# A change to a kernel

A Trainium2 kernel in raw Bass. Each change is traced through the code before it is run; then its result is given, and at the end why.

## The inputs

From the reference program:

~~~python
kernel_name = 'mk_decoder_postln_d2_seqx_r8_2ffb65'
~~~

The reference program's inputs, by name, type and shape:

~~~text
x: float32 [2, 256, 512]
ctx_4096: float32 [2, 512, 512]
mask_1x1xSxS2_ff0: float32 [1, 1, 256, 512]
L0_attn_wq: float32 [4096, 512]
L0_attn_wk: float32 [1024, 512]
L0_attn_wv: float32 [1024, 512]
L0_attn_wo: float32 [512, 4096]
L0_xattn_x1_scale: float32 [1]
L0_xattn_x1_zp: float32 [1]
L0_xattn_x2_scale: float32 [1]
L0_xattn_x2_zp: float32 [1]
L0_ffn_W_res: float32 [16, 512]
L0_ffn_W_pre: float32 [4, 512]
L0_ffn_W_post: float32 [4, 512]
L0_ffn_H_res_base: float32 [4, 4]
L0_ffn_H_pre_base: float32 [4]
L0_ffn_H_post_base: float32 [4]
L0_ffn_gate: float32 [1]
L0_ffn_W_branch: float32 [128, 128]
L1_attn_Wq: float32 [4096, 512]
L1_attn_Wk: float32 [1024, 512]
L1_attn_Wv: float32 [1024, 512]
L1_attn_Wo: float32 [512, 4096]
L1_attn_Wg: float32 [4096, 512]
L1_attn_Win: float32 [32, 512]
L1_attn_dt_bias: float32 [32]
L1_attn_A_log_bias: float32 [32]
L1_attn_gnorm_w: float32 [128]
L1_xattn_Wq: float32 [4096, 512]
L1_xattn_Wk: float32 [1024, 512]
L1_xattn_Wv: float32 [1024, 512]
L1_xattn_Wo: float32 [512, 4096]
L1_xattn_q_norm_w: float32 [128]
L1_xattn_k_norm_w: float32 [128]
L1_ffn_weight: float32 [512, 512]
L1_ffn_bias: float32 [512]
L1_ffn_lora_A: float32 [3, 16, 512]
L1_ffn_lora_B: float32 [3, 512, 16]
L1_ffn_lora_start_indices: int32 [4]
~~~

## The kernel

This version passes the check below. Parts that the changes do not touch are left out, as marked.

~~~python
from contextlib import ExitStack
import math
import concourse.bass as bass
from concourse import mybir
F32 = mybir.dt.float32
F32R = mybir.dt.float32r
BF16 = mybir.dt.bfloat16
I32 = mybir.dt.int32
ALU = mybir.AluOpType
ACT = mybir.ActivationFunctionType
AX = mybir.AxisListType
P = 128
B, L, D = 2, 256, 512
T = B * L
NT = T // P
KC = D // P
C = 512
CT = C // P
HD = 128
NG, GH = 8, 4
STEPS = GH * B
SCALE = 1.0 / math.sqrt(HD)
# ... lines 23 to 30 left out
def decoder_kernel(nc, a, out):
    sems = {}
    with ExitStack() as ctx:
# ... lines 34 to 37 left out
        def over(name, shape, host, skip=0):
            return nc.alloc_sbuf_tensor_at(name, shape, F32R, offset=address[host] + skip)
        def sem(name):
            if name not in sems:
                sems[name] = ctx.enter_context(nc.semaphore(name))
            return sems[name]
        def due(value):
            return not isinstance(value, int) or value > 0
        x = sb("x", [P, NT, D])
        xT = sb("xT", [P, KC, T])
        wq = [sb(f"wq{i}", [P, KC, GH * HD]) for i in range(2)]
        wkv = [sb(f"wkv{i}", [P, KC, 2 * HD]) for i in range(2)]
        wo = [sb(f"wo{i}", [P, GH, D]) for i in range(2)]
        wg = [sb(f"wg{i}", [P, KC, GH * HD]) for i in range(2)]
        qT = [sb(f"qT{i}", [P, GH, T]) for i in range(2)]
        kT = [sb(f"kT{i}", [P, B * C]) for i in range(2)]
        v = [sb(f"v{i}", [P, B * CT, HD]) for i in range(2)]
        attT = [sb(f"attT{i}", [P, GH, T]) for i in range(2)]
        tmp = [sb(f"tmp{i}", [P, T]) for i in range(8)]
# ... lines 57 to 60 left out
        identb = sb("identb", [P, P], BF16)
# ... lines 62 to 71 left out
        bank = [ctx.enter_context(nc.psum_tensor(f"bank{i}", [P, 512], F32)) for i in range(8)]
        q2 = sb("q2", [P, B * CT, D])
# ... lines 74 to 90 left out
        win = sb("win", [P, KC, NG * GH])
        hvec = sb("hvec", [NG * GH, 6])
        lower = sb("lower", [P, P])
        ones = sb("ones", [P, P])
# ... lines 95 to 98 left out
        qss = [sb(f"qss{i}", [P, 2, GH, NT]) for i in range(2)]
        loraA = sb("loraA", [P, KC, LORA * RANK])
        loraB = sb("loraB", [LORA * RANK + 1, D])
        low = sb("low", [64, T])
# ... lines 103 to 105 left out
        sig = [sb(f"sig{i}", [P, GH * HD]) for i in range(2)]
        ysq = sb("ysq", [P, 2, GH * HD], BF16)
# ... lines 108 to 122 left out
        def rope_psum_copies(eng, l, g, j, src):
# ... lines 124 to 126 left out
            if l == "l1":
                eng.activation(tmp[j % 2][:, :], src[:, :], ACT.Copy)
            eng.activation(tmp[2 + j % 2][0:64, :], src[64:128, :], ACT.Copy)
            eng.activation(tmp[2 + j % 2][64:128, :], src[0:64, :], ACT.Copy).then_inc(sem(f"{l}_unproj"), 1)
        def rope_sin_part(eng, l, g, j):
# ... lines 132 to 134 left out
            eng.tensor_tensor(halves(tmp[4 + j % 2]), halves(tmp[2 + j % 2]), per_batch(sin),
                              ALU.mult).then_inc(sem(f"{l}_sinp"), 1)
        def rope_cos_part(eng, l, g, j, src):
            eng.wait_ge(sem(f"{l}_unproj"), 5 * g + j + 1)
            eng.tensor_tensor(halves(tmp[j % 2]), halves(src), per_batch(cos),
                              ALU.mult).then_inc(sem(f"{l}_cosp"), 1)
        def rope_sum(eng, l, g, j, dst):
            if l == "l1":
                rope_cos_part(eng, l, g, j, tmp[j % 2])
            eng.wait_ge(sem(f"{l}_cosp"), 5 * g + j + 1)
            eng.wait_ge(sem(f"{l}_sinp"), 5 * g + j + 1)
            eng.tensor_tensor(dst, tmp[j % 2][:, :], tmp[4 + j % 2][:, :],
# ... lines 147 to 156 left out
        def split(pool, high, low, t, ready):
            one = ones[:, 0:1].broadcast_to([P, t.shape[2]])
# ... lines 159 to 162 left out
            for c in range(t.shape[1]):
                last = pool.tensor_tensor(low[:, c, :], t[:, c, :], high[:, c, :].bitcast(F32), ALU.subtract)
# ... lines 165 to 170 left out
        def out_split(eng, l, dst, t, heads, w):
            cols = slice(t * P, (t + 1) * P)
# ... lines 173 to 191 left out
        att_high = over("att_high", [P, GH, T], "attT0")
        att_low = over("att_low", [P, GH, T], "attT1")
        wq_high = [over(f"wq_high{i}", [P, KC, GH * HD], f"wg{i}") for i in range(2)]
        wq_low = [over(f"wq_low{i}", [P, KC, GH * HD], f"wq{i}") for i in range(2)]
        wo_low = [over(f"wo_low{i}", [P, GH, D], f"wo{i}") for i in range(2)]
        l0_wo_high = over("l0_wo_high", [P, GH, D], "wg1")
        l0_wk = [over(f"l0_wk{i}", [P, KC, HD], f"kT{i}", T * 4) for i in range(2)]
        l0_xT = ([over(f"l0_xT_high{c}", [P, T], host, at) for c, (host, at) in
                  enumerate((("sig0", 0), ("sig1", 0), ("amask", 0), ("amask", C * 4)))],
                 [over(f"l0_xT_low{c}", [P, T], host, C * 4)
# ... lines 202 to 213 left out
        def l0_tensor(pe):
            def key(n, freed):
# ... lines 216 to 218 left out
                project_split(pe, bank[1][:, :], l0_wk, slice(0, HD), l0_xT, "l0_proj")
            def value(n, p, tiles):
# ... lines 221 to 224 left out
                for t in tiles:
                    for c in range(KC):
                        last = pe.matmul(bank[6][:, t * P:(t + 1) * P], xT[:, c, t * P:(t + 1) * P],
                                         wkv[p][:, c, HD:2 * HD], start=(c == 0), stop=(c == KC - 1))
                if tiles[-1] == NT - 1:
                    last.then_inc(sem("l0_kvdone"), 1)
            def query(n, p, h, dst, freed):
                if h == 0:
                    if isinstance(n, int) and n == 0:
# ... lines 234 to 238 left out
                project_split(pe, dst[:, :], (wq_high[0], wq_low[p]), slice(h * HD, (h + 1) * HD), l0_xT, "l0_proj")
            def body(g, p, last):
                n = g + 1
                first = isinstance(g, int) and g == 0
                def scores(s):
# ... lines 244 to 253 left out
                    pe.matmul(dst[:, 0:P], identb[:, :], causal[:, :], start=False, stop=True)
                    pe.matmul(dst[:, P:3 * P], q1, kT[p][:, b * L:(b + 1) * L], start=True, stop=False,
                              skip_group_check=True)
                    pe.matmul(dst[:, 2 * P:3 * P], identb[:, :], causal[:, :], start=False, stop=True,
# ... lines 258 to 333 left out
            for _ in range(FILLERS):
                pe.matmul(bank[5][:, 0:L], tmp[6][:, 0:P], tmp[6][:, 0:L], start=True, stop=True)
# ... lines 336 to 342 left out
        def l0_scalar(act):
            def value(n, p):
# ... lines 345 to 347 left out
                act.activation(v[p][:, 0:NT, :].rearrange("p a b -> p (a b)"), bank[6][:, :], ACT.Copy)\
                   .then_inc(sem("l0_v"), 1)
            def body(g, p, last):
                n = g + 1
                first = isinstance(g, int) and g == 0
# ... lines 353 to 361 left out
                def turned(s):
# ... lines 363 to 365 left out
                    act.activation(probT[s % 2][:, :, :].rearrange("p a b -> p (a b)")[:, 0:3 * P],
                                   bank[5][:, 0:3 * P], ACT.Copy).then_inc(sem("l0_turned"), 1)
                def headed(s):
# ... lines 369 to 373 left out
                    act.activation(att_high[:, h, b * L:(b + 1) * L], bank[7 if s % 2 == 0 else 2][:, 0:L],
                                   ACT.Copy).then_inc(sem("l0_headed"), 1)
                def query_weights(chunks):
                    act.wait_ge(sem(f"l0_wq{1 - p}"), 8 * (n - (1 - p)) + 16)
                    act.wait_ge(sem("l0_proj"), 5 * g + 5)
                    for c in chunks:
                        act.activation(wq_high[0][:, c, :], wq[1 - p][:, c, :], ACT.Copy).then_inc(sem("l0_high"), 1)
                def out_weights(chunks):
# ... lines 382 to 384 left out
                    for c in chunks:
                        act.activation(l0_wo_high[:, c, :], wo[p][:, c, :], ACT.Copy).then_inc(sem("l0_high"), 1)
# ... lines 387 to 417 left out
            for c in range(KC):
                act.activation(l0_xT[0][c][:, :], xT[:, c, :], ACT.Copy).then_inc(sem("high_part"), 1)
            act.wait_ge(sem("l0_wkv0"), 16)
            act.activation(l0_wk[0][:, :, :], wkv[0][:, :, 0:HD], ACT.Copy).then_inc(sem("split"), 1)
            act.wait_ge(sem("l0_wq0"), 16)
            for c in range(KC):
                act.activation(wq_high[0][:, c, :], wq[0][:, c, :], ACT.Copy).then_inc(sem("high_part"), 1)
# ... lines 425 to 428 left out
        def l0_gpsimd(pool):
            def split_keys(n, p):
# ... lines 431 to 434 left out
                split(pool, l0_wk[0], l0_wk[1], wkv[p][:, :, 0:HD], l0_wk_ready(n))
            def body(g, p, last):
                n = g + 1
                def low_chunks(chunks, at, high, low, t):
                    for c in chunks:
                        pool.wait_ge(sem("l0_high"), at(c))
                        pool.tensor_tensor(low[:, c, :], t[:, c, :], high[:, c, :].bitcast(F32), ALU.subtract)\
# ... lines 442 to 444 left out
                if isinstance(g, int) and g == 0:
                    rope_sin_part(pool, "l0", 0, 3)
                rope_sin_part(pool, "l0", g, 4)
                if isinstance(g, int) and g == 0:
# ... lines 449 to 458 left out
                if not isinstance(g, int) or g < NG - 2:
# ... lines 460 to 467 left out
        def l0_vector(dve):
            def body(g, p, last):
                n = g + 1
                first = isinstance(g, int) and g == 0
# ... lines 472 to 490 left out
                def rest(s):
                    at, b, h = l0_step(p, s)
                    dve.wait_ge(sem("l0_headed"), 8 * g + s + 1)
                    at = (slice(None), h, slice(b * L, (b + 1) * L))
                    dve.tensor_tensor(att_low[at], bank[7 if s % 2 == 0 else 2][:, 0:L],
                                      att_high[at].bitcast(F32), ALU.subtract).then_inc(sem("att_low"), 1)
                def quantise(k):
                    if isinstance(g, int) and g in (1, NG - 2):
# ... lines 499 to 506 left out
                        fake_quant(dve, q2[:, t, :], 1, "quant_c", 4 * t)
                for s in range(STEPS):
# ... lines 509 to 535 left out
                    if 4 <= s <= 6 and not last:
                        if s == 4:
                            if due(8 * g):
                                dve.wait_ge(sem("l0_score"), 8 * g)
                            rope_sum(dve, "l0", n, 0, kT[1 - p][:, 0:T])
# ... lines 541 to 553 left out
            dve.memset(tmp[6][:, 0:L], 0.0).then_inc(sem("filled"), 1)
            for c in range(KC):
                dve.wait_ge(sem("high_part"), c + 1)
                dve.tensor_tensor(l0_xT[1][c][:, :], xT[:, c, :], l0_xT[0][c][:, :].bitcast(F32), ALU.subtract)\
                   .then_inc(sem("low_part"), 1)
            dve.wait_ge(sem("split"), 1)
            dve.tensor_tensor(l0_wk[1][:, :, :], wkv[0][:, :, 0:HD], l0_wk[0][:, :, :].bitcast(F32), ALU.subtract)\
               .then_inc(sem("split"), 1)
            for c in range(KC):
                dve.wait_ge(sem("high_part"), KC + c + 1)
                dve.tensor_tensor(wq_low[0][:, c, :], wq[0][:, c, :], wq_high[0][:, c, :].bitcast(F32),
                                  ALU.subtract).then_inc(sem("low_part"), 1)
            dve.wait_ge(sem("ld_const"), 6 * 16)
            for j, to in enumerate((kT[0][:, 0:T], qT[0][:, 0, :])):
# ... lines 568 to 586 left out
        def ln_rows(dve, n, k):
            dve.wait_ge(sem("ln_rstd"), 2 * n + k + 1)
            for t in PAIRS[k]:
                dve.tensor_scalar(x[:, t, :], x[:, t, :], mv[:, t, 0:1], lnr[:, 1, t:t + 1],
                                  ALU.subtract, ALU.mult).then_inc(sem("ln_x"), 1)
# ... lines 592 to 606 left out
        def ln_split_tile(dve, n, t):
            dve.wait_ge(sem("ln_xT"), NT * n + t + 1)
            cols = slice(t * P, (t + 1) * P)
            dve.tensor_tensor(xT_low[:, :, cols],
                              turn_bank(n, t)[:, :].rearrange("p (c t) -> p c t", c=KC),
                              xT_high[:, :, cols].bitcast(F32), ALU.subtract).then_inc(sem("low_part"), 1)
# ... lines 613 to 620 left out
        def last_row(dve, t):
            dve.wait_ge(sem("ln_rstd"), 2 * 5 + t)
            dve.tensor_scalar(x[:, t, :], x[:, t, :], mv[:, t, 0:1], lnr[:, 1, t:t + 1],
                              ALU.subtract, ALU.mult).then_inc(sem("ln_x"), 1)
# ... lines 625 to 628 left out
        def ln_scalar(act, n, k, high=None):
            for t in PAIRS[k]:
                act.wait_ge(sem("ln_turn"), NT * n + t + 1)
                dst = xT[:, :, t * P:(t + 1) * P] if high is None else high[:, :, t * P:(t + 1) * P]
                act.activation(dst, turn_bank(n, t)[:, :].rearrange("p (c t) -> p c t", c=KC), ACT.Copy)\
                   .then_inc(sem("ln_xT"), 1)
        def fake_quant(eng, t, k, done, seen=0):
            s, z, r = quant[:, 2 * k:2 * k + 1], quant[:, 2 * k + 1:2 * k + 2], quant[:, 4 + k:5 + k]
            src, dst = t if isinstance(t, tuple) else (t, t)
            for n, (a0, a1, o0, o1) in enumerate(((r, z, ALU.mult, ALU.add), (0.0, 255.0, ALU.max, ALU.min),
                                                  (ROUND, ROUND, ALU.add, ALU.subtract),
                                                  (z, s, ALU.subtract, ALU.mult))):
# ... lines 641 to 644 left out
        def cross_vector(dve):
            def quantised(t):
                dve.wait_ge(sem("ln_xT"), t + 1)
                cols = slice(t * P, (t + 1) * P)
# ... lines 649 to 666 left out
        def cross_tensor(pe, t):
# ... lines 668 to 674 left out
            for c in range(KC):
                last = pe.matmul(bank[OUT_BANKS[t]][:, :], attT[0][:, c, t * P:(t + 1) * P],
                                 q2[:, (t // 2) * CT + c, :], start=(c == 0), stop=(c == KC - 1))
# ... lines 678 to 691 left out
        def mix_scalar(act):
            for k in range(2):
                for t in PAIRS[k]:
                    act.wait_ge(sem("ln_x"), NT * 1 + t + 1)
                    act.activation(tmp[t][:, :], x[:, t, :], ACT.Square, accum_out=ssq[:, 0, t:t + 1])\
# ... lines 697 to 714 left out
        def mix_vector(dve):
# ... lines 716 to 733 left out
            dve.tensor_tensor(e, pp, mb, ALU.subtract).then_inc(sem("soft_in"), 1)
            z4, t4, h4 = rows4(zlog[:, :, :]), rows4(ztmp[:, :, :]), rows4(hres[:, :, :])
            step(dve, dve.tensor_scalar(zlog[:, :, :], mix[:, :, 0:16], 1.0 / TAU, None, ALU.mult))
            for side in range(2):
# ... lines 738 to 742 left out
                dve.tensor_tensor(t4, src, wide(mx), ALU.subtract).then_inc(sem("sink_vector"), 1)
# ... lines 744 to 788 left out
            for t in range(NT):
                acc = tmp[4 + t]
# ... lines 791 to 810 left out
        def sink_rounds(eng, who, r0, n, h4=None, over_rows=None, over_cols=None):
            for k in range(n):
                for side in range(2):
                    half_step = 2 * (r0 + k) + side
                    factor = zsm[:, 4 + side, :]
                    if who == "pool":
# ... lines 817 to 822 left out
                        else:
                            eng.tensor_tensor(fac[:, side, :], factor, ones[:, 0:16], ALU.mult).then_inc(sem("gathered"), 1)
# ... lines 825 to 836 left out
        def branch_pre(act, t):
# ... lines 838 to 840 left out
            for j in range(STREAMS):
                last = act.activation(tmp[t][:, j * P:(j + 1) * P], bank[BRANCH_BANKS[t]][:, j * P:(j + 1) * P],
                                      ACT.Copy, scale=soft[:, 0, t * 8 + j:t * 8 + j + 1])
            last.then_inc(sem("branch_part"), 1)
        def branch_post(act, t):
            for i in range(STREAMS):
                last = act.activation(tmp[4 + t][:, i * P:(i + 1) * P], bank[6][:, t * P:(t + 1) * P],
                                      ACT.Copy, scale=soft[:, 0, t * 8 + 4 + i:t * 8 + 5 + i])
            last.then_inc(sem("branch_part"), 1)
        def sink_scalar(act):
# ... lines 851 to 861 left out
            unit = len(KV_FIRST)
            for i, count in enumerate(KV_WINDOWS):
                for k in range(count):
                    kv_copy(act, unit)
                    unit += 1
# ... lines 867 to 890 left out
        def decay(b, blk):
            flat = probT[b][:, :, :].rearrange("p a b -> p (a b)")
            return flat[:, blk * 512:(blk + 1) * 512] if blk < 2 else tmp[6 + b][:, :]
        L1_OUT = [3, 4, 6, 7]
        Z_BANKS = [2, 5]
        xT_high = over("xT_high", [P, KC, T], "q2")
        l1_xT = ([xT_high[:, c, :] for c in range(KC)],
                 [over(f"l1_xT_low{c}", [P, T], host, T * 4)[:, :] for c, host in enumerate(("kT0", "kT1", "v0", "v1"))])
        l1_wk = [over(f"l1_wk{i}", [P, KC, HD], "amask", i * C * 4) for i in range(2)]
        l1_wq_high = over("l1_wq_high", [P, KC, GH * HD], "wq1")
        l1_wg = [over(f"l1_wg_{part}", [P, KC, GH * HD], host) for part, host in (("high", "wg1"), ("low", "wg0"))]
        l1_wo_high = over("l1_wo_high", [P, GH, D], "wo1")
        L1_HIGH, L1_LOW, L1_ATT = 2 * KC, 2 * KC, STEPS * NG
        def high_weights(act, high, t):
            for c in range(KC):
                last = act.activation(high[:, c, :], t[:, c, :], ACT.Copy)
            last.then_inc(sem("high_part"), 1)
        def low_weights(eng, done, high, low, t):
            for c in range(KC):
                last = eng.tensor_tensor(low[:, c, :], t[:, c, :], high[:, c, :].bitcast(F32), ALU.subtract)
# ... lines 911 to 919 left out
        def l1_split_keys(pool, n, p):
# ... lines 921 to 924 left out
            split(pool, l1_wk[0], l1_wk[1], wkv[p][:, :, 0:HD], L0_SPLIT + 4 * n + 2)
        def dt_tensor(pe):
            pe.wait_ge(sem("ld_l1"), 16 * 4)
            pe.wait_ge(sem("ln_xT"), NT * 3)
            for c in range(KC):
                last = pe.matmul(bank[7][0:NG * GH, :], win[:, c, :], xT[:, c, :], start=(c == 0), stop=(c == KC - 1))
# ... lines 931 to 937 left out
        def dt_scalar(act):
# ... lines 939 to 941 left out
            for c in range(KC):
                act.activation(xT_high[:, c, :], xT[:, c, :], ACT.Copy).then_inc(sem("high_part"), 1)
# ... lines 944 to 953 left out
        def dt_vector(dve):
            dve.wait_ge(sem("dt_scalar"), 1)
            step(dve, dve.tensor_scalar(hvec[:, 3:4], hvec[:, 2:3], -1.0, None, ALU.mult))
            for c in range(KC):
                dve.wait_ge(sem("high_part"), L1_HIGH + 1 + c + 1)
                dve.tensor_tensor(l1_xT[1][c], xT[:, c, :], l1_xT[0][c].bitcast(F32), ALU.subtract)\
# ... lines 960 to 966 left out
            step(dve, dve.scalar_tensor_tensor(row(3), row(2), -1.0, row(1), ALU.add, ALU.subtract))
            step(dve, dve.scalar_tensor_tensor(row(3), row(0), 0.0, row(3), ALU.max, ALU.subtract))
# ... lines 969 to 971 left out
            for t in range(NT):
                tile = slice(t * P, (t + 1) * P)
                last = dve.tensor_tensor_scan(row(6)[:, tile], ones[0:NG * GH, :], row(0)[:, tile], 0.0,
# ... lines 975 to 1011 left out
        def l1_tensor(pe):
            def key(n, dst):
# ... lines 1014 to 1016 left out
                project_split(pe, dst[:, :], l1_wk, slice(0, HD), l1_xT, "l1_proj")
            def value(n, p, tiles, dst):
# ... lines 1019 to 1022 left out
                for t in tiles:
                    for c in range(KC):
                        last = pe.matmul(dst[:, t * P:(t + 1) * P], xT[:, c, t * P:(t + 1) * P],
                                         wkv[p][:, c, HD:2 * HD], start=(c == 0), stop=(c == KC - 1))
                if tiles[-1] == NT - 1:
                    last.then_inc(sem("l1_kvdone"), 1)
            def body(g, p, last_group):
                n = g + 1
                g_first = isinstance(g, int) and g == 0
                def query(h):
# ... lines 1033 to 1041 left out
                    project_split(pe, bank[(h + 1) % 2][:, :], (l1_wq_high, wq_low[0]),
                                  slice(h * HD, (h + 1) * HD), l1_xT, "l1_proj")
# ... lines 1044 to 1069 left out
                def outputs(b, c):
# ... lines 1071 to 1076 left out
                    for h in range(GH):
                        hs = slice(h * P, (h + 1) * P)
# ... lines 1079 to 1084 left out
                def turn_z(m):
                    pe.wait_ge(sem("l1_z"), 4 * g + m + 1)
                    pe.wait_ge(sem("att_low"), L1_ATT + 4 * g + m - 1)
                    for h in range(GH):
                        last = pe.transpose(bank[Z_BANKS[m % 2]][:, h * P:(h + 1) * P],
                                            q2[:, KC + m, h * P:(h + 1) * P], ident[:, :])
# ... lines 1091 to 1098 left out
                if isinstance(g, int) and g == 0:
# ... lines 1100 to 1129 left out
        def l1_scalar(act):
            def value(n, p, src):
# ... lines 1132 to 1134 left out
                act.activation(v[p][:, 0:NT, :].rearrange("p a b -> p (a b)"), src[:, :], ACT.Copy)\
                   .then_inc(sem("l1_v"), 1)
            def body(g, p, last_group):
# ... lines 1138 to 1145 left out
                def sigmoid(t):
# ... lines 1147 to 1151 left out
                    act.activation(s[:, :], q2[:, KC + t, :], ACT.Exp, scale=-1.0).then_inc(sem("l1_sig"), 1)
                    act.wait_ge(sem("l1_sig"), at + 1)
                    act.activation(s[:, :], s[:, :], ACT.Ln, bias=ones[:, 0:1]).then_inc(sem("l1_sig"), 1)
# ... lines 1155 to 1164 left out
                def headed(n):
# ... lines 1166 to 1168 left out
                    act.activation(att_high[:, :, n * P:(n + 1) * P],
                                   bank[Z_BANKS[n % 2]][:, :].rearrange("p (h t) -> p h t", h=GH), ACT.Copy,
# ... lines 1171 to 1206 left out
            act.activation(cols[:, :, :].rearrange("p a b -> p (a b)"), bank[5][:, 0:320], ACT.Copy)\
# ... lines 1208 to 1213 left out
        def l1_gpsimd(pool):
            def body(g, p, last_group):
                n = g + 1
                def gated(t):
                    pool.wait_ge(sem("l1_sig"), 3 * (4 * g + t + 1))
                    pool.tensor_tensor(q2[:, KC + t, :], q2[:, KC + t, :], sig[t % 2][:, :],
# ... lines 1220 to 1251 left out
        def l1_vector(dve):
            def body(g, p, last_group):
                def exponents(b, c):
# ... lines 1255 to 1258 left out
                    for h in range(GH):
                        last = dve.scalar_tensor_tensor(decay(b, 2 * c)[:, h * P:(h + 1) * P],
                                                        grow(b, p)[:, h, c * P:(c + 1) * P],
                                                        gc[p][:, 2 * b + c, h:h + 1], lower[:, :],
                                                        ALU.subtract, ALU.add)
                    if c:
                        last.then_inc(sem("l1_dsub"), 1)
                def clamp(t):
# ... lines 1267 to 1269 left out
                    dve.tensor_scalar(q2[:, KC + t, :], bank[(t + 1) % 2][:, :], -44.0, None, ALU.max)\
                       .then_inc(sem("l1_gclamp"), 1)
                def weights(b):
                    dve.wait_ge(sem("l1_dexp"), 2 * g + b + 1)
                    for n, col in enumerate((4 + 2 * b, 8 + b, 5 + 2 * b)):
                        dve.wait_ge(sem("l1_score"), 6 * g + 3 * b + n + 1)
                        for h in range(GH):
                            hs = slice(h * P, (h + 1) * P)
# ... lines 1278 to 1281 left out
                def mean(n):
                    dve.wait_ge(sem("l1_ysq"), 4 * g + n + 1)
                    dve.tensor_scalar(yss[n % 2][:, 1, :], yss[n % 2][:, 0, :], 1.0 / HD, 1e-5,
                                      ALU.mult, ALU.add).then_inc(sem("l1_ymean"), 1)
                def gated(n):
                    dve.wait_ge(sem("l1_yrms"), 4 * g + n + 1)
                    dve.wait_ge(sem("l1_sil"), 4 * g + n + 1)
                    z = q2[:, KC + n, :]
                    for h in range(GH):
                        hs = slice(h * P, (h + 1) * P)
# ... lines 1292 to 1294 left out
                def rest(n):
                    dve.wait_ge(sem("l1_headed"), 4 * g + n + 1)
                    at = (slice(None), slice(None), slice(n * P, (n + 1) * P))
                    dve.scalar_tensor_tensor(att_low[at],
                                             bank[Z_BANKS[n % 2]][:, :].rearrange("p (h t) -> p h t", h=GH),
                                             dvec[:, 0:1], att_high[at].bitcast(F32), ALU.mult, ALU.subtract)\
# ... lines 1301 to 1331 left out
                if not last_group:
                    if due(6 * g):
                        dve.wait_ge(sem("l1_score"), 6 * g)
                    rope_sum(dve, "l1", n, 0, kT[1 - p][:, 0:T])
# ... lines 1336 to 1352 left out
            rope_sum(dve, "l1", 0, 0, kT[0][:, 0:T])
# ... lines 1354 to 1358 left out
        KV_FIRST = [0, 3]
# ... lines 1360 to 1379 left out
        def kv_tensor(pe):
            def body(g, p):
                if isinstance(g, int) and g == 0:
# ... lines 1383 to 1386 left out
                for n in range(len(KV_FIRST) if isinstance(g, int) and g == 0 else 0, 4):
# ... lines 1388 to 1390 left out
                if isinstance(g, int) and g == 1:
# ... lines 1392 to 1410 left out
        def mix_branch_sums(pe):
            for t in range(NT):
                pe.wait_ge(sem("branch_part"), t + 1)
                for j in range(STREAMS):
                    last = pe.matmul(bank[6][:, t * P:(t + 1) * P], ident[:, :], tmp[t][:, j * P:(j + 1) * P],
                                     start=(j == 0), stop=(j == STREAMS - 1))
            last.then_inc(sem("branch"), 1)
        def kv_copy(act, unit):
            g, n = unit // 4, unit % 4
            p = g % 2
            act.wait_ge(sem("kv_proj"), unit + 1)
            if n == 0 and g >= 2:
                act.wait_ge(sem(f"kv_out{p}"), 32 * (g // 2))
            home = KV_FIRST[unit] if unit < len(KV_FIRST) else KV_BANKS[n % 2]
            src = bank[home][:, :].rearrange("p (t c) -> p t c", t=2)
            for dst, at in ((logit, 0), (prob, HD)):
                last = act.activation(flat(dst[p])[:, n * 256:(n + 1) * 256].rearrange("p (t c) -> p t c", t=2),
                                      src[:, :, at:at + HD], ACT.Copy)
            last.then_inc(sem("kv_copied"), 1)
        xT_low = over("xT_low", [P, KC, T], "xT")
        x_xT = [[t[:, c, :] for c in range(KC)] for t in (xT_high, xT_low)]
        X_SPLIT = L0_SPLIT + 4 * NG - 1
        X_LOW = (STEPS + NT) * NG
        wo_high = over("wo_high", [P, GH, D], "q2", KC * T * 4)
        def raw_keys(p, half_):
            return tmp[4 * p + half_]
        def x_load_keys(sp, g, p):
            if due(2 * (g - 1)):
                sp.wait_ge(sem("x_kturn"), 2 * (g - 1))
            for half_ in range(2):
                sp.dma_start(raw_keys(p, half_)[:, :],
                             a["kv_keys"][bass.ds(g, 1)][:, :, half_ * 512:(half_ + 1) * 512].rearrange("a p n -> (a p) n"))\
                  .then_inc(sem(f"x_keys{p}"), 16)
            if due(4 * (g - 1)):
                sp.wait_ge(sem("x_proj"), 4 * (g - 1))
            sp.dma_start(wq[p][:, :, :], weights_of("x_wq", g))\
              .then_inc(sem(f"x_wq{p}"), 16)
        def x_load_values(sp, g, p):
            if due(8 * (g - 1)):
                sp.wait_ge(sem("x_value"), 8 * (g - 1))
            sp.dma_start(flat(v[p]), a["kv_values"][bass.ds(g, 1)].rearrange("a p n -> (a p) n")).then_inc(sem(f"x_values{p}"), 16)
        def x_load_outputs(sp, g, p):
            if due(4 * (g - 1)):
                sp.wait_ge(sem("x_out"), 4 * (g - 1))
            sp.dma_start(wo[p][:, :, :], weights_of("x_wo", g)).then_inc(sem(f"x_wo{p}"), 16)
        VALUE_BANKS = [2, 7]
        q_high = over("q_high", [P, GH, T], "qT0")
        q_low = [over(f"q_low{h}", [P, T], f"wkv{h // 2}", h % 2 * T * 4) for h in range(GH)]
        p_high = [over(f"p_high{i}", [P, CT, L], f"probT{i}") for i in range(2)]
        p_low = [over(f"p_low{i}", [P, CT, L], "qT1", i * CT * L * 4) for i in range(2)]
        v_high = [over(f"v_high{i}", [P, B * CT, HD], host) for i, host in enumerate(("tmp6", "sig0"))]
# ... lines 1462 to 1467 stand in the diff
            pool.tensor_tensor(low[:, c, :], t[:, c, :], high[:, c, :].bitcast(F32), ALU.subtract)\
                .then_inc(sem(done), 1)
        def x_wo_chunk(g, c, last_group):
            return 2 + (2 * KC + 2) * g + (0 if last_group else KC + 2) + c + 1
        def x_wq_chunk(m, c):
            return 2 + c + 1 if isinstance(m, int) and m == 1 else 2 + (2 * KC + 2) * (m - 1) + c + 1
        def x_v_chunk(m, c):
            return c + 1 if isinstance(m, int) and m == 0 else 2 + KC + (2 * KC + 2) * (m - 1) + c + 1
        def v_half(t, c):
            return t[:, c * CT:(c + 1) * CT, :].rearrange("p t d -> p (t d)")
        def x_step(p, s):
            return (p, s // GH, s % GH) if s >= 0 else (1 - p, 1, STEPS + s - GH)
        def ffn_chunk(c):
            return x_wo_chunk(NG - 1, KC - 1, True) + c + 1
        def x_tensor(pe):
            def query(m, p, h, freed):
                if h == 0:
                    if isinstance(m, int) and m == 0:
                        pe.wait_ge(sem("split"), X_SPLIT + 2)
                    else:
                        pe.wait_ge(sem("x_split"), x_wq_chunk(m, KC - 1))
                if freed:
                    pe.wait_ge(sem(freed[0]), freed[1])
                project_split(pe, bank[h % 2][:, :], (wq_high[p], wq_low[p]),
# ... lines 1492 to 1500 stand in the diff
                if turned is not None:
                    pe.wait_ge(sem("x_plow"), turned)
                for t in range(4):
                    last = pe.transpose(bank[5 + half_][:, t * P:(t + 1) * P],
                                        raw_keys(p, half_)[:, t * P:(t + 1) * P], ident[:, :])
                last.then_inc(sem("x_kturn"), 1)
            def body(g, p, last_group):
                n = g + 1
                first = isinstance(g, int) and g == 0
                def scores(s):
                    b, h = s // GH, s % GH
                    if b == 0:
                        pe.wait_ge(sem("x_qlow"), 4 * g + h + 1)
                    if h == 0:
                        pe.wait_ge(sem("x_klow"), 2 * g + b + 1)
                    keys_ = slice(b * C, (b + 1) * C)
                    for c in range(2):
                        if due(16 * g + 2 * s + c - 1):
                            pe.wait_ge(sem("x_scaled"), 16 * g + 2 * s + c - 1)
                        rows_ = slice(b * L + c * P, b * L + (c + 1) * P)
                        product(pe, bank[3 + c][:, :], (q_high[:, h, rows_], q_low[h][:, rows_]),
                                (k_high[p][:, keys_], k_low[p][:, keys_]), True, True).then_inc(sem("x_score"), 1)
                def turn_probs(s):
                    pe.wait_ge(sem("x_norm"), 16 * g + 2 * s + 2)
                    for half_ in range(2):
                        if due(16 * g + 2 * s + half_ - 1):
                            pe.wait_ge(sem("x_plow"), 16 * g + 2 * s + half_ - 1)
                        if s == 6 and half_ == 0 and not last_group:
                            pe.wait_ge(sem("x_klow"), 2 * n + 1)
                        if s == -1 and half_ == 1:
                            pe.wait_ge(sem("x_klow"), 2 * g + 2)
                        for kt in range(2):
# ... lines 1533 to 1540 left out
                        pe.wait_ge(sem("x_split"), x_v_chunk(g, 1))
# ... lines 1542 to 1557 left out
                    pe.wait_ge(sem("x_split"), x_wo_chunk(g, KC - 1, last_group))
# ... lines 1559 to 1590 left out
                if last_group:
                    w = (wo_high, wo_low[p])
                    turn_probs(7)
                    pe.wait_ge(sem("x_scaled"), 16 * g + 16)
                    pe.wait_ge(sem("att_low"), X_LOW + 8 * g + 7)
                    out_split(pe, "x", bank[3], 2, [0, 1, 2], w)
                    values(7)
                    out_split(pe, "x", bank[4], 3, [0, 1, 2], w)
                    pe.wait_ge(sem("att_low"), X_LOW + 8 * g + 8)
                    out_split(pe, "x", bank[3], 2, [3], w)
                    out_split(pe, "x", bank[4], 3, [3], w)
            for h in range(2):
                query(0, 0, h, None)
            for half_ in range(2):
                turn_keys(0, 0, half_, None)
            for h in range(2):
                query_sums(0, h)
            piped_groups(nc.tensor, body)
        def x_squares(act, m, p, half_):
            if half_ == 0:
                act.wait_ge(sem(f"x_keys{p}"), 16 * (m - p) + 32)
            for t in range(half_ * CT, (half_ + 1) * CT):
                last = act.activation(ysq[:, half_, t % CT * P:(t % CT + 1) * P],
                                      raw_keys(p, half_)[:, t % CT * P:(t % CT + 1) * P], ACT.Square,
                                      accum_out=kss[:, 0, t:t + 1])
            last.then_inc(sem("x_ksq"), 1)
        def x_scalar(act):
            def query(m, p, h):
                act.wait_ge(sem("x_proj"), 4 * m + h + 1)
                if due(16 * (m - 1) + 2 * (GH + h) + 2):
                    act.wait_ge(sem("x_score"), 16 * (m - 1) + 2 * (GH + h) + 2)
                act.activation(q_high[:, h, :], bank[h % 2][:, :], ACT.Copy)
# ... lines 1623 to 1628 stand in the diff
                act.activation(v_half(v_high[p], half_), v_half(v[p], half_), ACT.Copy).then_inc(sem("x_high"), 1)
            def keys_out(m, p, half_):
                act.wait_ge(sem("x_kturn"), 2 * m + half_ + 1)
                act.activation(k_high[p][:, half_ * C:(half_ + 1) * C], bank[5 + half_][:, :], ACT.Copy,
                               scale=dvec[:, 3:4]).then_inc(sem("x_k"), 1)
            def body(g, p, last_group):
                n = g + 1
                first = isinstance(g, int) and g == 0
                def exps(s):
                    act.wait_ge(sem("x_max"), 8 * g + s + 1)
                    if due(16 * g + 2 * (s - 1)):
                        act.wait_ge(sem("x_turn"), 16 * g + 2 * (s - 1))
                    for c in range(2):
                        last = act.activation(prob[s % 2][:, c, :], logit[s % 2][:, c, :], ACT.Exp,
                                              bias=rmax[s % 2][:, c:c + 1], accum_out=rsum[s % 2][:, c:c + 1])
                    last.then_inc(sem("x_exp"), 1)
                def normalise(s):
                    act.wait_ge(sem("recip"), STEPS * NG + 8 * g + s + 1)
                    act.activation(prob[s % 2][:, 1, :], prob[s % 2][:, 1, :], ACT.Copy,
                                   scale=rsum[s % 2][:, 3:4]).then_inc(sem("x_norm"), 1)
                def turned(s):
                    if due(8 * g + s - 1):
                        act.wait_ge(sem("x_value"), 8 * g + s - 1)
                    for half_ in range(2):
                        act.wait_ge(sem("x_turn"), 16 * g + 2 * s + half_ + 1)
                        act.activation(p_high[s % 2][:, 2 * half_:2 * half_ + 2, :].rearrange("p a b -> p (a b)"),
                                       bank[5 + half_][:, :], ACT.Copy).then_inc(sem("x_turned"), 1)
                def headed(s):
                    at, b, h = x_step(p, s)
                    if s >= 0 and h == 0:
                        if due(4 * g - 2 + 2 * b):
                            act.wait_ge(sem("x_out"), 4 * g - 2 + 2 * b)
                    act.wait_ge(sem("x_value"), 8 * g + s + 1)
                    act.activation(att_high[:, h, b * L:(b + 1) * L], bank[VALUE_BANKS[s % 2]][:, 0:L],
                                   ACT.Copy).then_inc(sem("x_headed"), 1)
# ... lines 1664 to 1675 left out
                more = not isinstance(g, int) or g < NG - 2
                for s in range(STEPS):
                    if s or not first:
                        turned(s - 1)
                    exps(s)
                    normalise(s)
                    if first and s in (1, 2):
                        if s == 1:
                            act.wait_ge(sem("l1_gate"), 4 * NG)
                        query_weights(1, 1, (2 * s - 2, 2 * s - 1))
                    if s == 4:
                        out_weights((0, 1, 2))
                    if s == 5:
                        out_weights((3,))
                    if s in (6, 7) and more:
                        query_weights(g + 2, p, (2 * s - 12, 2 * s - 11))
                    if s in (6, 7) and last_group:
                        act.wait_ge(sem("ld_ffn"), 16 * 5)
                        for c in (2 * s - 12, 2 * s - 11):
                            high_chunk(act, "x_high", wq_high[0], wq[0], c)
                        if s == 7:
                            act.activation(lora_high[:, :, :], loraA[:, :, :], ACT.Copy).then_inc(sem("x_high"), 1)
                    if s < 2:
                        query(g, p, s + 2)
                    if s in (4, 5) and not last_group:
                        query(n, 1 - p, s - 4)
                    if s in (2, 3) and not last_group:
                        x_squares(act, n, 1 - p, s - 2)
                        high_values(n, 1 - p, s - 2)
                    if s in (6, 7) and not last_group:
                        keys_out(n, 1 - p, s - 6)
                    if s or not first:
                        headed(s - 1)
# ... lines 1709 to 1714 stand in the diff
                keys_out(0, 0, half_)
            for half_ in range(2):
                high_values(0, 0, half_)
            piped_groups(nc.scalar, body)
        def x_gpsimd_first(pool):
            pool.wait_ge(sem("high_part"), L1_HIGH + 2 + KC + 3 * (NG - 1) + 2)
            low_weights(pool, "split", wq_high[0], wq_low[0], wq[0])
        def x_key_pow(pool, m):
            pool.wait_ge(sem("x_kmean"), m + 1)
            mean, rms = (kss[:, k, :].rearrange("p (b t) -> p b t", b=B) for k in (1, 2))
# ... lines 1725 to 1731 stand in the diff
            def low_values(m, p):
                for half_ in range(2):
                    pool.wait_ge(sem("x_high"), x_v_chunk(m, half_))
                    pool.tensor_tensor(v_half(v_low[p], half_), v_half(v[p], half_),
                                       v_half(v_high[p], half_).bitcast(F32), ALU.subtract)\
                        .then_inc(sem("x_split"), 1)
            def body(g, p, last_group):
                def out_weights(chunks):
                    for c in chunks:
                        pool.wait_ge(sem("x_high"), x_wo_chunk(g, c, last_group))
                        low_chunk(pool, "x_split", wo_high, wo_low[p], wo[p], c)
                def query_weights(m, pm, chunks):
                    for c in chunks:
                        pool.wait_ge(sem("x_high"), x_wq_chunk(m, c))
                        low_chunk(pool, "x_split", wq_high[pm], wq_low[pm], wq[pm], c)
                first = isinstance(g, int) and g == 0
                query_pow(g, p, 2)
                if first:
                    query_weights(1, 1, (0, 1))
                query_pow(g, p, 3)
                if first:
                    query_weights(1, 1, (2, 3))
                if not last_group:
                    low_values(g + 1, 1 - p)
                    x_key_pow(pool, g + 1)
                out_weights((0, 1, 2))
                if not last_group:
                    query_pow(g + 1, 1 - p, 0)
                out_weights((3,))
                if not last_group:
                    query_pow(g + 1, 1 - p, 1)
                if not isinstance(g, int) or g < NG - 2:
                    query_weights(g + 2, p, (0, 1, 2, 3))
                if last_group:
                    for c in range(KC):
                        pool.wait_ge(sem("x_high"), ffn_chunk(c))
                        low_chunk(pool, "x_split", wq_high[0], wq_low[0], wq[0], c)
# ... lines 1769 to 1774 stand in the diff
            piped_groups(nc.gpsimd, body)
        def x_key_mean(dve, m):
            dve.wait_ge(sem("x_ksq"), 2 * m + 2)
            dve.tensor_scalar(kss[:, 1, :], kss[:, 0, :], 1.0 / HD, 1e-5, ALU.mult, ALU.add)\
               .then_inc(sem("x_kmean"), 1)
        def x_vector(dve):
            def norm_keys(m, p):
                dve.wait_ge(sem("x_krms"), m + 1)
                for half_ in range(2):
                    k = raw_keys(p, half_)[:, :].rearrange("p (t c) -> p t c", t=CT)
                    rms = kss[:, 2, half_ * CT:(half_ + 1) * CT].unsqueeze(2).broadcast_to([P, CT, HD])
                    dve.tensor_tensor(k, k, rms, ALU.mult).then_inc(sem("x_kn"), 1)
            def keys_rest(m, p, half_):
                dve.wait_ge(sem("x_k"), 2 * m + half_ + 1)
                at = (slice(None), slice(half_ * C, (half_ + 1) * C))
                dve.scalar_tensor_tensor(k_low[p][at], bank[5 + half_][:, :], dvec[:, 3:4],
                                         k_high[p][at].bitcast(F32), ALU.mult, ALU.subtract)\
                   .then_inc(sem("x_klow"), 1)
            def query_rest(m, p, h):
                dve.wait_ge(sem("x_q"), 4 * m + h + 1)
                dve.tensor_tensor(q_low[h][:, :], bank[h % 2][:, :], q_high[:, h, :].bitcast(F32),
# ... lines 1796 to 1802 stand in the diff
                first = isinstance(g, int) and g == 0
                def logits(s):
                    b, h = s // GH, s % GH
                    dve.wait_ge(sem("x_qrms"), 4 * g + h + 1)
                    if due(8 * g + s - 1):
                        dve.wait_ge(sem("x_exp"), 8 * g + s - 1)
                    for c in range(2):
                        dve.wait_ge(sem("x_score"), 16 * g + 2 * s + c + 1)
                        dve.scalar_tensor_tensor(logit[s % 2][:, c, :], bank[3 + c][:, :],
                                                 qss[p][:, 1, h, 2 * b + c:2 * b + c + 1], amask[:, c, :],
                                                 ALU.mult, ALU.add).then_inc(sem("x_scaled"), 1)
                    dve.wait_ge(sem("x_scaled"), 16 * g + 2 * s + 2)
                    dve.tensor_reduce(rmax[s % 2][:, 0:2], logit[s % 2][:, :, :], AX.X, ALU.max, negate=True)\
                       .then_inc(sem("x_max"), 1)
                def normalise(s):
                    dve.wait_ge(sem("x_exp"), 8 * g + s + 1)
                    dve.reciprocal(rsum[s % 2][:, 2:4], rsum[s % 2][:, 0:2]).then_inc(sem("recip"), 1)
                    dve.wait_ge(sem("recip"), STEPS * NG + 8 * g + s + 1)
                    dve.tensor_scalar(prob[s % 2][:, 0, :], prob[s % 2][:, 0, :], rsum[s % 2][:, 2:3], None,
                                      ALU.mult).then_inc(sem("x_norm"), 1)
                def probs_rest(s):
                    for half_ in range(2):
                        dve.wait_ge(sem("x_turned"), 16 * g + 2 * s + half_ + 1)
                        at = (slice(None), slice(2 * half_, 2 * half_ + 2), slice(None))
                        dve.tensor_tensor(p_low[s % 2][at].rearrange("p a b -> p (a b)"), bank[5 + half_][:, :],
                                          p_high[s % 2][at].rearrange("p a b -> p (a b)").bitcast(F32),
                                          ALU.subtract).then_inc(sem("x_plow"), 1)
                def low(s):
                    at, b, h = x_step(p, s)
                    dve.wait_ge(sem("x_headed"), 8 * g + s + 1)
                    at = (slice(None), h, slice(b * L, (b + 1) * L))
                    dve.tensor_tensor(att_low[at], bank[VALUE_BANKS[s % 2]][:, 0:L], att_high[at].bitcast(F32),
                                      ALU.subtract).then_inc(sem("att_low"), 1)
# ... lines 1836 to 1894 left out
        lora_high = over("lora_high", [P, KC, LORA * RANK], "cols")
        lora_low = over("lora_low", [P, KC, LORA * RANK], "loraA")
        FFN_LOW = L1_LOW + KC + NG + NT
        def ffn_tensor(pe):
            def low_rank(k):
                pe.wait_ge(sem("low_part"), FFN_LOW + 2 * k + 2)
                pe.wait_ge(sem("x_split"), ffn_chunk(KC))
                cols = slice(k * L, (k + 1) * L)
# ... lines 1903 to 1906 left out
            def whole(t):
                cols = slice(t * P, (t + 1) * P)
# ... lines 1909 to 1911 left out
                        pe.wait_ge(sem("x_split"), ffn_chunk(c))
# ... lines 1913 to 1967 left out
        def _(sp):
            sp.dma_start(ones[:, :], a["ones"]).then_inc(sem("ld_xT"), 16)
            sp.dma_start(xT[:, :, :], a["xT"]).then_inc(sem("ld_xT"), 16)
            l0_load_group(sp, 0, 0)
            for dst, name in ((ident, "ident"), (cos, "cos"), (sin, "sin"), (keys, "keys"), (causal, "causal"),
                              (identb, "identb")):
# ... lines 1974 to 1980 left out
            sp.dma_start(q2[:, :, :], a["ctx"]).then_inc(sem("ld_ctx"), 16)
# ... lines 1982 to 1984 left out
            for dst, name in ((win[:, :, :], "win"), (hvec[:, 0:2], "hvec"), (lower[:, :], "lower"),
# ... lines 1986 to 2118 left out
def kernel(**inputs):
# ... lines 2120 to 2124 left out
    def feature_major(w):
        return w.T.reshape(KC, P, -1).transpose(1, 0, 2)
# ... lines 2127 to 2130 left out
    def out_by_group(w):
        return w.reshape(D, NG, GH, HD).transpose(1, 3, 2, 0)
    g = {k: np.asarray(v) for k, v in inputs.items()}
    rows = np.arange(L)
    freq = 1.0 / 10000.0 ** (np.arange(0, HD, 2, dtype=f32) / HD)
    angle = (rows.astype(f32)[:, None] * freq[None, :]).T
# ... lines 2137 to 2141 left out
    arrays = {
        "x": g["x"].reshape(NT, P, D).transpose(1, 0, 2),
        "xT": feature_major(g["x"].reshape(T, D)),
        "ident": np.eye(P, dtype=f32),
        "identb": np.eye(P).astype(mb.dt.np(mb.dt.bfloat16)),
# ... lines 2147 to 2162 left out
        "win": feature_major(g["L1_attn_Win"]),
        "hvec": np.stack([g["L1_attn_dt_bias"], g["L1_attn_A_log_bias"]], axis=1),
        "lower": np.where(upper.T, f32(MASKED), f32(0.0)),
        "ones": np.ones((P, P), f32),
# ... lines 2167 to 2187 left out
    aps["g_rows"] = nc.dram_tensor("g_rows", (NG * GH, T), mb.dt.float32, kind="Internal").ap()
    for name in ("kv_keys", "kv_values"):
        aps[name] = nc.dram_tensor(name, (NG, P, B * C), mb.dt.float32, kind="Internal").ap()
    out = nc.dram_tensor("out", (T, D), mb.dt.float32, kind="ExternalOutput").ap()
# ... lines 2192 to 2194 left out
~~~

## The check

Each version is built for the chip and then run in the instruction-level simulator with its race detector on. The run must end, and the outputs must be finite and agree with the reference within bounds. A version can fail by a data race, a semaphore race, a deadlock, NaN or inf, wrong values, a read of memory that it has not written, or a refusal by the build. The simulator fills memory that was never written with NaN and refuses most reads of bytes that still belong to an earlier tile.

## Change 1, to the kernel above

~~~diff
--- before.py
+++ after.py
@@ -1462,6 +1462,9 @@
         v_low = [over(f"v_low{i}", [P, B * CT, HD], f"v{i}") for i in range(2)]
         k_high = [over(f"k_high{i}", [P, B * C], f"kT{i}") for i in range(2)]
         k_low = [over("k_low0", [P, B * C], "klow0"), over("k_low1", [P, B * C], "wmix")]
+        sq_high = [over(f"sq_high{i}", [P, T], "q2", (KC + i) * T * 4) for i in range(2)]
+        sq_low = [over(f"sq_low{i}", [P, T], f"tmp{2 + i}") for i in range(2)]
+        unit = over("unit", [P, 2], "win")
         def high_chunk(act, done, high, t, c):
             act.activation(high[:, c, :], t[:, c, :], ACT.Copy).then_inc(sem(done), 1)
         def low_chunk(pool, done, high, low, t, c):
@@ -1492,9 +1495,12 @@
                               slice(h * HD, (h + 1) * HD), x_xT, "x_proj")
             def query_sums(m, h):
                 pe.wait_ge(sem("x_qlow"), 4 * m + h + 1)
+                pe.wait_ge(sem("x_sqlow"), 4 * m + h + 1)
                 for t in range(NT):
-                    last = pe.matmul(bank[h % 2][:, t:t + 1], tmp[2 + h % 2][:, t * P:(t + 1) * P],
-                                     ones[:, 0:1], start=True, stop=True)
+                    rows_ = slice(t * P, (t + 1) * P)
+                    dst = bank[h % 2][:, 2 * t:2 * t + 2]
+                    pe.matmul(dst, sq_high[h % 2][:, rows_], unit[:, :], start=True, stop=False)
+                    last = pe.matmul(dst, sq_low[h % 2][:, rows_], unit[:, :], start=False, stop=True)
                 last.then_inc(sem("x_qss"), 1)
             def turn_keys(m, p, half_, turned):
                 pe.wait_ge(sem("x_kn"), 2 * m + half_ + 1)
@@ -1623,6 +1629,8 @@
                 if due(4 * m + h - 1):
                     act.wait_ge(sem("x_qss"), 4 * m + h - 1)
                 act.activation(tmp[2 + h % 2][:, :], bank[h % 2][:, :], ACT.Square).then_inc(sem("x_q"), 1)
+                act.wait_ge(sem("x_q"), 4 * m + h + 1)
+                act.activation(sq_high[h % 2][:, :], tmp[2 + h % 2][:, :], ACT.Copy).then_inc(sem("x_sqhigh"), 1)
             def high_values(m, p, half_):
                 if half_ == 0:
                     act.wait_ge(sem(f"x_values{p}"), 8 * (m - p) + 16)
@@ -1709,6 +1717,7 @@
                 if last_group:
                     turned(7)
                     headed(7)
+            act.activation(unit[:, :], ones[:, 0:2], ACT.Copy)
             query(0, 0, 0)
             query(0, 0, 1)
             for half_ in range(2):
@@ -1725,7 +1734,13 @@
             pool.tensor_tensor(rms, mean, half[:, :].unsqueeze(1).broadcast_to([P, B, CT]), ALU.pow)\
                 .then_inc(sem("x_krms"), 1)
         def x_gpsimd(pool):
+            def squares_rest(m, h):
+                pool.wait_ge(sem("x_sqhigh"), 4 * m + h + 1)
+                pool.tensor_tensor(sq_low[h % 2][:, :], tmp[2 + h % 2][:, :], sq_high[h % 2][:, :].bitcast(F32),
+                                   ALU.subtract).then_inc(sem("x_sqlow"), 1)
             def query_pow(m, p, h):
+                if h >= 2 or not (isinstance(m, int) and m == 0):
+                    squares_rest(m, h)
                 pool.wait_ge(sem("x_qmean"), 4 * m + h + 1)
                 pool.tensor_tensor(qss[p][:, 1, h, :], qss[p][:, 0, h, :], half[:, :], ALU.pow)\
                     .then_inc(sem("x_qrms"), 1)
@@ -1769,6 +1784,8 @@
                     pool.wait_ge(sem("x_high"), ffn_chunk(KC))
                     pool.tensor_tensor(lora_low[:, :, :], loraA[:, :, :], lora_high[:, :, :].bitcast(F32),
                                        ALU.subtract).then_inc(sem("x_split"), 1)
+            for h in range(2):
+                squares_rest(0, h)
             query_pow(0, 0, 0)
             query_pow(0, 0, 1)
             low_values(0, 0)
@@ -1796,7 +1813,7 @@
                                   ALU.subtract).then_inc(sem("x_qlow"), 1)
             def query_mean(m, p, h):
                 dve.wait_ge(sem("x_qss"), 4 * m + h + 1)
-                dve.tensor_scalar(qss[p][:, 0, h, :], bank[h % 2][:, 0:NT], HD * 1e-5, None, ALU.add)\
+                dve.tensor_scalar(qss[p][:, 0, h, :], bank[h % 2][:, 0:2 * NT:2], HD * 1e-5, None, ALU.add)\
                    .then_inc(sem("x_qmean"), 1)
             def body(g, p, last_group):
                 n = g + 1
~~~

### Trace

1. The hunks, in order.
 - Hunk 1 adds views: `sq_high0/1` on `q2` at `(KC + i) * T * 4`, `sq_low0/1` on `tmp2/tmp3`, and `unit` on `win`.
 - Hunk 2: `query_sums` on PE waits for `x_sqlow`. It runs two matmuls per tile into two columns of `bank[h % 2]`.
 - Hunk 3: ACT `query` waits for its own `x_q`, copies `tmp[2 + h % 2]` to `sq_high`, and increments `x_sqhigh`.
 - Hunk 4: ACT writes `unit` from `ones[:, 0:2]` at the start.
 - Hunk 5: Pool `squares_rest` waits for `x_sqhigh`, writes `sq_low` and increments `x_sqlow`. `query_pow` calls it, except for m = 0 with h < 2.
 - Hunk 6: Pool calls it for (0, 0) and (0, 1) first.
 - Hunk 7: `query_mean` reads columns `0:2 * NT:2`.

2. Addresses in `q2`. The shape is [128, B*CT, D] = [128, 8, 512] at 4 bytes, which is 16384 bytes per partition. `xT_high` takes 0 to 8192. `sq_high0` starts at 4 * 512 * 4 = 8192 and ends at 10240; `sq_high1` is 10240 to 12288. Both lie inside `q2`. Another printed view is `wo_high = over("wo_high", [P, GH, D], "q2", KC * T * 4)`: it starts at 8192 and has four chunks of 2048 bytes, ending at 16384. Chunk 0 of `wo_high` is therefore exactly `sq_high0`, and chunk 1 is exactly `sq_high1`. Question: are their lifetimes apart? Step 6 follows this.

3. Semaphore counts and cycles. `x_sqhigh` and `x_sqlow` each rise by one per (m, h), in h order, so `4 * m + h + 1` fits. Start: ACT makes `query(0,0,0)` and `(0,0,1)`, with `x_qss` waits of -1 and 0 that `due` skips; Pool does `squares_rest(0, 0)` and `(0, 1)`; PE reaches `query_sums(0, h)` after `turn_keys`. In group 0, ACT issues query 2 at s = 0 after `normalise(0)`. Pool `query_pow(0,0,2)` waits for it. At the middle, Pool does `out_weights((0, 1, 2))`, then `query_pow(g + 1, 1 - p, 0)`; ACT at s = 4 issues the three weight chunks and then `query(n, 1 - p, 0)`, the same order. Then both do chunk 3 and query 1. No cycle appears in the printed lines; PE's interleaving inside the body is left out.

4. The squares themselves. Pool reads `tmp[2 + h % 2]` and writes it in place as `sq_low`, element for element, after `x_sqhigh`, which ACT raises when its read is complete. The next ACT write of that tmp waits for `x_qss` at `4m + h - 1`, the sums two heads earlier, which in turn waited for `x_sqlow`. This closes both `tmp` and reuse of `sq_high` by the next query. Operands are SBUF on Pool, so the PSUM restriction does not arise.

5. `unit` and the bank. `win` is [128, 4, 32]; `unit` uses its first 8 bytes. The last printed reader of `win` is `dt_tensor`, long before. The write of `unit` precedes the first `x_sqhigh` on ACT, which the Trainium skill calls a strict FIFO, and PE waits through Pool's `x_sqlow`. PSUM columns 0 to 7 hold four pairs; `start=True` then `stop=True` on each pair runs one after another, so each group is finished before the next clears the bank's bits. The clear leaves data alone, so the finished pairs stay. Stride 2 reads columns 0, 2, 4, 6: four values for `NT` = 4. This closes.

6. Back to step 2, with g = 0, p = 0, n = 1. ACT at s = 4 runs `out_weights((0, 1, 2))`. Its body on ACT is left out, but Pool's counterpart waits for `x_high` at `x_wo_chunk(g, c, last_group)` and then runs `low_chunk(pool, "x_split", wo_high, wo_low[p], wo[p], c)`, which reads `wo_high[:, c, :]`. So ACT's chunk write is what that wait covers. In the same trip of the loop, `if s in (4, 5) and not last_group: query(n, 1 - p, s - 4)` writes `sq_high[0]`, bytes 8192 to 10240, over chunk 0.

7. Is there an order between Pool's read of chunk 0 and that ACT write? ACT's waits in `query(1, 1, 0)` are `x_proj` at 5, `x_score` at 0 + 2 * 4 + 2 = 10, `x_qss` at 3, and its own `x_q` at 5.
 - Pool's `x_split` counts: 2 after `low_values(0, 0)`, 6 after the four wq chunks, 8 after `low_values(1, 1)`, and wo chunk 0 makes 9 (`x_wo_chunk(0, 0)` = 2 + 6 + 1).
 - PE's `query(1, ...)` waits for `x_wq_chunk(1, KC - 1)` = 6, short of 9.
 - `x_score` 10 needs earlier `x_scaled`, `x_klow`, `x_qlow`; logits need `x_qrms` up to 4, raised by `query_pow(0,0,3)` before `out_weights` on Pool.
 - `x_qss` 3 belongs to head 2.
 - The printed PE wait tied to wo is `x_wo_chunk(g, KC - 1, last_group)` = 12. It cannot stand before the projection that ACT needs here, since chunk 3 is issued by ACT only at s = 5, after this query, and that would stop the original kernel.
 None of them includes Pool's chunk-0 read, so nothing orders the two.

8. Is the same true later? At s = 5, `query(n, 1 - p, 1)` writes chunk 1's bytes. Pool's chunk 1 read comes before its `squares_rest(n, 0)`, but ACT's waits there are `x_proj` 6, `x_score` 12 and `x_qss` 4 (head 3 of group 0), so that pair is unordered too. Independently, PE reads `wo_high` in `out_split` after `x_split` 12, when chunks 0 and 1 already hold squares; the products would be wrong even if the race came out well. In the last group no `query(n, ...)` runs, so only its chunks survive.

9. Start of the stage: the earlier contents of `q2[:, KC + m, :]` are read by layer 1's `turn_z` on PE. `query(0,0,0)` waits for `x_proj` 1, raised by PE after those transposes in its in-order stream. This closes.

10. Weighing. The certain fault is the aliasing of `sq_high0/1` with `wo_high` chunks 0 and 1. Met first is ACT's write of `sq_high[0]` in group 0 at s = 4 against Pool's unordered read of `wo_high[:, 0, :]`. The race detector should report it on any schedule that keeps these waits. The forecast is a data race.

Verdict before the run: it fails with a data race (chance of passing: 3 in 100).

### Result

The version failed with a data race.

~~~text
RaceCondition: Single-core race (core 0)
WRITE(sq_high0_98) without proper synchronization with prior op READ(wo_high_80) which is Pool instruction #525, but this WRITE is only synchronized with Pool instructions through #521.
Prior Instruction I-4641 :  PL TensorTensor wait:S[x_high]>=9 out=[dt.float32r@wo_low0_55_set:[[2048, 128], [1, 512]]] in=[dt.float32@wo0_set:[[2048, 128], [1, 512]], dt.float32@wo_high_80_set:[[2048, 128], [1, 512]]] op=AluOpType.subtract  update:S[x_split]++1
Current Instruction I-2430 : ACT Activation wait:S[x_q]>=5 out=[dt.float32r@sq_high0_98_set:[[512, 128], [1, 512]]] in=[dt.float32@tmp2_set:[[512, 128], [1, 512]], 0, 1, 0] func=ActivationFunctionType.Copy  update:S[x_sqhigh]++1
~~~

## Trying a fix

Steps 6 to 8 found it: ACT's I-2430 on `sq_high0` meets Pool's I-4641, #525, ordered only through #521. The lifetimes overlap, so a wait cannot serve; the high parts need other bytes. As bf16 they fit `ysq`, scratch of `x_squares`, half by half.

~~~diff
--- before.py
+++ after.py
@@ -1463,7 +1463,8 @@
         k_high = [over(f"k_high{i}", [P, B * C], f"kT{i}") for i in range(2)]
         k_low = [over("k_low0", [P, B * C], "klow0"), over("k_low1", [P, B * C], "wmix")]
-        sq_high = [over(f"sq_high{i}", [P, T], "q2", (KC + i) * T * 4) for i in range(2)]
+        sq_high = [ysq[:, i, :] for i in range(2)]
         sq_low = [over(f"sq_low{i}", [P, T], f"tmp{2 + i}") for i in range(2)]
         unit = over("unit", [P, 2], "win")
+        unit_high = nc.alloc_sbuf_tensor_at("unit_high", [P, 2], BF16, offset=address["win"] + 8)
         def high_chunk(act, done, high, t, c):
             act.activation(high[:, c, :], t[:, c, :], ACT.Copy).then_inc(sem(done), 1)
@@ -1500,5 +1501,5 @@
                     rows_ = slice(t * P, (t + 1) * P)
                     dst = bank[h % 2][:, 2 * t:2 * t + 2]
-                    pe.matmul(dst, sq_high[h % 2][:, rows_], unit[:, :], start=True, stop=False)
+                    pe.matmul(dst, sq_high[h % 2][:, rows_], unit_high[:, :], start=True, stop=False)
                     last = pe.matmul(dst, sq_low[h % 2][:, rows_], unit[:, :], start=False, stop=True)
                 last.then_inc(sem("x_qss"), 1)
@@ -1631,4 +1632,5 @@
                 act.activation(tmp[2 + h % 2][:, :], bank[h % 2][:, :], ACT.Square).then_inc(sem("x_q"), 1)
                 act.wait_ge(sem("x_q"), 4 * m + h + 1)
+                act.wait_ge(sem("x_ksq"), 2 * m + 2)
                 act.activation(sq_high[h % 2][:, :], tmp[2 + h % 2][:, :], ACT.Copy).then_inc(sem("x_sqhigh"), 1)
             def high_values(m, p, half_):
@@ -1719,4 +1721,5 @@
                     headed(7)
             act.activation(unit[:, :], ones[:, 0:2], ACT.Copy)
+            act.activation(unit_high[:, :], ones[:, 0:2], ACT.Copy)
             query(0, 0, 0)
             query(0, 0, 1)
@@ -1737,5 +1740,5 @@
             def squares_rest(m, h):
                 pool.wait_ge(sem("x_sqhigh"), 4 * m + h + 1)
-                pool.tensor_tensor(sq_low[h % 2][:, :], tmp[2 + h % 2][:, :], sq_high[h % 2][:, :].bitcast(F32),
+                pool.tensor_tensor(sq_low[h % 2][:, :], tmp[2 + h % 2][:, :], sq_high[h % 2][:, :],
                                    ALU.subtract).then_inc(sem("x_sqlow"), 1)
             def query_pow(m, p, h):
~~~

`wo_high` keeps its bytes. `x_squares` overwrites half 0 or 1 of `ysq` only after `exps(2)` or `exps(3)`, whose `x_max` follows the sums of head 2 or 3. The new `x_ksq` wait counts increments that ACT likely raised already, the first pair in a left-out line. Pool's residual still restores what bf16 drops. Risks are mixed dtypes on Pool, an unseen view on `ysq` or `win`, and a second fault. A pass is likelier than not. Chance of passing: 77 in 100.

The patched version was refused by the build.

~~~text
AssertionError: SBUF tensor unit_high_101 offset=206664 not aligned to 32
  line 2212, in kernel: decoder_kernel(nc, aps, out)
  line 1468, in decoder_kernel: unit_high = nc.alloc_sbuf_tensor_at("unit_high", [P, 2], BF16, offset=address["win"] + 8)
~~~

### A second try, on top of the first

The first patch fell short before anything ran, so the run shows nothing yet of the move to `ysq`. The build refuses `unit_high_101`: its offset 206664 is not aligned to 32. The patch placed it at `address["win"] + 8`, directly behind the 8 bytes of `unit`. Hence `win` starts at 206656, which is 32 times 6458, and 8 more breaks the rule. The repair has to supply the next multiple of 32 that does not overlap `unit`: 206688, or `address["win"] + 32`. The row of `win` is [KC, NG * GH] = 4 times 32 elements of 4 bytes, 512 bytes, so the 4 bytes of `unit_high` at 32 to 36 stay inside it. The other new name, `sq_high`, is a slice of `ysq` and asks for no address.

~~~diff
--- before.py
+++ after.py
@@ -1466,5 +1466,5 @@
         sq_low = [over(f"sq_low{i}", [P, T], f"tmp{2 + i}") for i in range(2)]
         unit = over("unit", [P, 2], "win")
-        unit_high = nc.alloc_sbuf_tensor_at("unit_high", [P, 2], BF16, offset=address["win"] + 8)
+        unit_high = nc.alloc_sbuf_tensor_at("unit_high", [P, 2], BF16, offset=address["win"] + 32)
         def high_chunk(act, done, high, t, c):
             act.activation(high[:, c, :], t[:, c, :], ACT.Copy).then_inc(sem(done), 1)
~~~

The offset 206688 is a multiple of 32 and lies in `win`, clear of `unit`, so this refusal goes. The `ysq` move then meets the check for the first time: Pool subtracting a bf16 operand from an fp32 one, a bf16 matmul opening a sum that an F32R one closes, and the order against `x_squares`. Bf16 and fp32 matmuls already share sums in the `identb` lines, and the waits are traced, so a pass is likely. Chance of passing: 78 in 100.

The patched version passed the check.

The pass confirms the 32-byte offset and the move to `ysq`, though the version was not run on a chip. The patch cures the fault: `wo_high` shares no byte with the squares. It gives up an F32R high part for a bf16 one; that Pool's residual, held as F32R, "restores what bf16 drops" is shown only within the check's bounds. That `ysq` has no other reader, and that "Bf16 and fp32 matmuls already share sums", rests on left-out lines. No run tested the `x_ksq` wait alone.

## Why change 1 failed

The deciding rule, which the message applies, is that an overwrite must be ordered after the earlier read. Before the change the two views printed on `q2` for this stage, `xT_high` and `wo_high`, met at byte 8192 and shared nothing.

A chip would be harmed: the Trainium skill's architecture page calls unsynchronized access to the same memory by independent engines a real hazard, and Pool could subtract squares instead of weights (not run).

The trace in hindsight. The forecast and its cause were right. Step 2 found the overlap; steps 6 and 7 decided it. Recounted: `x_split` 9, `x_score` 10, `x_qss` 3 and `x_wq_chunk` 6 hold.

Step 8 goes beyond the printed waits in "when chunks 0 and 1 already hold squares". `x_split` 12 follows Pool's `squares_rest(1, 0)`, which guarantees only chunk 0; ACT and Pool both reach head 1 after chunk 3.

Its "that pair is unordered too" rests on left-out PE lines: `query_sums(1, 0)` waits for `x_sqlow` 5, after Pool's chunk 1 read, and could order the pair if PE issues it before the projection of head 1. Its "only its chunks survive" can hold for chunks 0 and 1 alone: `sq_high0/1` end at byte 12288, so they never touch chunks 2 and 3 of any group.

The pass of the patched version shows no race in the `unit`, `tmp` and column changes as they stand there.

To carry over. When a new view is laid over a host buffer, compute its byte range against every other view of that host, and check for each overlap, within a loop trip and across trips, that each view's writes are ordered after the other view's earlier reads and writes, and that no data still to be read is overwritten.
